# A change to a kernel

A Trainium2 kernel in Tile for eight cores. Each change is traced through the code before it is run; then its result is given, and at the end why.

## The inputs

From the reference program:

~~~python
kernel_name = 'mk_decoder_preln_d1_seqx_r8_41138e'
~~~

The reference program's inputs, by name, type and shape, before any split over the cores:

~~~text
x: bfloat16 [32, 64, 512]
ctx_1024: bfloat16 [32, 64, 128]
mask_SxS2_ff0: bfloat16 [64, 64]
L0_attn_in_proj_w: bfloat16 [18560, 512]
L0_attn_conv_w: bfloat16 [10240, 1, 4]
L0_attn_conv_b: bfloat16 [10240]
L0_attn_dt_bias: bfloat16 [128]
L0_attn_A_log: bfloat16 [128]
L0_attn_D: bfloat16 [128]
L0_attn_norm_w: bfloat16 [8192]
L0_attn_out_w: bfloat16 [512, 8192]
L0_ffn_A: bfloat16 [4, 16, 512]
L0_ffn_B: bfloat16 [4, 512, 16]
L0_ffn_Wr: bfloat16 [4, 512]
~~~

## The kernel

This version passes the check below.

~~~python
import concourse.bass as bass
from concourse import mybir
from concourse.masks import make_identity
AF = mybir.ActivationFunctionType
ALU = mybir.AluOpType
AX = mybir.AxisListType
BF = mybir.dt.bfloat16
F32 = mybir.dt.float32
CORES = ("core_a", "core_b", "hbm")
GROUPS = [list(range(8))]
EPS = 1e-5
def input_shard_spec():
    return {
        "x": (CORES, None, None),
        "ctx_1024": (CORES, None, None),
        "L0_attn_dt_bias": (CORES,),
        "L0_attn_A_log": (CORES,),
        "L0_attn_D": (CORES,),
        "L0_attn_norm_w": (CORES,),
        "L0_attn_out_w": (None, CORES),
    }
def kernel(tc, ins, outs):
    nc = tc.nc
    out = outs[0]
    x_in = ins["x"]
    w_in = ins["L0_attn_in_proj_w"]
    cw_in = ins["L0_attn_conv_w"]
    cb_in = ins["L0_attn_conv_b"]
    V, S, G, T = nc.vector, nc.scalar, nc.gpsimd, nc.tensor
    from contextlib import ExitStack
    with ExitStack() as es:
        cst = es.enter_context(tc.sbuf_pool(name="cst", bufs=1))
        wk = es.enter_context(tc.sbuf_pool(name="wk", bufs=2))
        prt = es.enter_context(tc.sbuf_pool(name="prt", bufs=1))
        raw_es = ExitStack()
        raw = raw_es.enter_context(tc.sbuf_pool(name="raw", bufs=1))
        pp = es.enter_context(tc.psum_pool(name="pp", bufs=2))
        def psA(shape, dt=F32, name="psA"):
            return pp.tile(shape, dt, tag="A", bufs=2, name=name)
        def psS(shape, dt=F32, name="psS"):
            return pp.tile(shape, dt, tag="S", bufs=2, name=name)
        x_raw = cst.tile([128, 2, 512], BF, name="x_raw")
        nc.sync.dma_start(out=x_raw[:], in_=x_in[:, :, :].rearrange("(q s) t c -> (s t) q c", q=2))
        pid = nc.sync.partition_id()
        w_raw = raw.tile([128, 18, 512], BF, name="w_raw")
        wdt_raw = raw.tile([16, 512], BF, name="wdt_raw")
        cw = cst.tile([128, 10, 4], BF, name="cw")
        cbBC = cst.tile([128, 2], BF, name="cbBC")
        ow_raw = raw.tile([128, 4, 1024], BF, name="ow_raw")
        nc.sync.dma_start(out=w_raw[:, 16, :], in_=w_in[bass.ds(pid * 128 + 16384, 128), :])
        nc.sync.dma_start(out=w_raw[:, 17, :], in_=w_in[bass.ds(pid * 128 + 17408, 128), :])
        wx = w_in[bass.ds(pid * 1024 + 8192, 1024), :].rearrange("(c p) h -> p c h", p=128)
        wz = w_in[bass.ds(pid * 1024, 1024), :].rearrange("(c p) h -> p c h", p=128)
        nc.sync.dma_start(out=w_raw[:, 8:12, :], in_=wx[:, 0:4, :])
        nc.sync.dma_start(out=wdt_raw[:], in_=w_in[bass.ds(pid * 16 + 18432, 16), :])
        nc.sync.dma_start(out=w_raw[:, 12:16, :], in_=wx[:, 4:8, :])
        nc.sync.dma_start(out=cw[:, 8, :], in_=cw_in[bass.ds(pid * 128 + 8192, 128), :, :].rearrange("p o k -> p (o k)"))
        nc.sync.dma_start(out=cw[:, 9, :], in_=cw_in[bass.ds(pid * 128 + 9216, 128), :, :].rearrange("p o k -> p (o k)"))
        nc.sync.dma_start(out=cw[:, 0:8, :], in_=cw_in[bass.ds(pid * 1024, 1024), :, :].rearrange("(c p) o k -> p c (o k)", p=128))
        nc.sync.dma_start(out=w_raw[:, 0:8, :], in_=wz)
        nc.sync.dma_start(out=cbBC[:, 0:1], in_=cb_in[bass.ds(pid * 128 + 8192, 128)].unsqueeze(1))
        nc.sync.dma_start(out=cbBC[:, 1:2], in_=cb_in[bass.ds(pid * 128 + 9216, 128)].unsqueeze(1))
        cbx = cst.tile([128, 8, 64], BF, name="cbx")
        V.memset(cbx[:], 0.0)
        for r in range(2):
            nc.sync.dma_start(out=cbx[64 * r:64 * r + 1, :, :],
                              in_=cb_in[bass.ds(pid * 1024, 1024)].rearrange("(c r d) -> r c d", r=2, d=64)[r:r + 1])
        nc.sync.dma_start(out=ow_raw[:], in_=ins["L0_attn_out_w"][:, :].rearrange("(c p) k -> p c k", p=128))
        dtb = cst.tile([128, 16], BF, name="dtb")
        alog = cst.tile([128, 16], BF, name="alog")
        dsk = cst.tile([128, 16], BF, name="dsk")
        for t_, nm in ((alog, "L0_attn_A_log"), (dtb, "L0_attn_dt_bias"), (dsk, "L0_attn_D")):
            S.dma_start(out=t_[:], in_=ins[nm][:].unsqueeze(0).broadcast_to([128, 16]))
        nw = cst.tile([128, 8], BF, name="nw")
        ctxr = cst.tile([128, 4, 128], BF, name="ctxr")
        msk = cst.tile([128, 64], BF, name="msk")
        fa = cst.tile([68, 512], BF, name="fa")
        fb = cst.tile([128, 4, 4, 16], BF, name="fb")
        nc.sync.dma_start(out=nw[:], in_=ins["L0_attn_norm_w"][:].rearrange("(c p) -> p c", p=128))
        for r in range(2):
            nc.sync.dma_start(out=ctxr[64 * r:64 * r + 64], in_=ins["ctx_1024"][:, :, :].rearrange("s t c -> t s c"))
        for r in range(2):
            nc.sync.dma_start(out=msk[64 * r:64 * r + 64], in_=ins["mask_SxS2_ff0"][:, :])
        nc.sync.dma_start(out=fa[0:64, :], in_=ins["L0_ffn_A"][:, :, :].rearrange("e r f -> (e r) f"))
        nc.sync.dma_start(out=fa[64:68, :], in_=ins["L0_ffn_Wr"][:, :])
        for e in range(4):
            nc.sync.dma_start(out=fb[:, :, e, :], in_=ins["L0_ffn_B"][e].rearrange("(c p) r -> p c r", p=128))
        ident = cst.tile([128, 128], BF, name="ident")
        make_identity(nc, ident[:])
        mhalf = cst.tile([128, 1], F32, name="mhalf")
        G.memset(mhalf[:], -0.5)
        trig = cst.tile([128, 128], BF, name="trig")
        G.memset(trig[:], 1.0)
        G.affine_select(out=trig[:], in_=trig[:], pattern=[[-1, 128]], compare_op=ALU.is_gt, fill=0.0, base=0, channel_multiplier=1)
        G.memset(trig[64:128, 0:64], 0.0)
        tri = cst.tile([128, 64], BF, name="tri")
        G.memset(tri[:], 1.0)
        for r in range(2):
            G.affine_select(out=tri[64 * r:64 * r + 64, :], in_=tri[64 * r:64 * r + 64, :], pattern=[[1, 64]],
                            compare_op=ALU.is_ge, fill=0.0, base=0, channel_multiplier=-1)
        onez = cst.tile([128, 64], BF, name="onez")
        G.memset(onez[:], 0.0)
        for r in range(2):
            G.memset(onez[64 * r:64 * r + 1, :], 1.0)
        XP, BP = [], []
        for b in range(1):
            t_ = cst.tile([128, 8, 8, 67], BF, name=f"xp{b}")
            G.memset(t_[:, :, :, 0:3], 0.0)
            XP.append(t_)
            t2 = cst.tile([128, 2, 8, 67], BF, name=f"bp{b}")
            G.memset(t2[:, :, :, 0:3], 0.0)
            BP.append(t2)
        es.enter_context(tc.manual_schedule(engines={mybir.EngineType.PE, mybir.EngineType.Activation, mybir.EngineType.DVE}))
        def ln_stats(src, n=128):
            st = wk.tile([n, 6], F32, tag="ln_st", name="ln_st")
            mv = wk.tile([n, 2], F32, tag="ln_mv", name="ln_mv")
            rs = wk.tile([n, 1], F32, tag="ln_rs", name="ln_rs")
            V.bn_stats(st[:], src)
            V.bn_aggr(mv[:], st[:])
            V.tensor_scalar(rs[:], mv[:, 1:2], EPS, None, op0=ALU.add)
            G.tensor_tensor(rs[:], rs[:], mhalf[0:n, :], op=ALU.pow)
            return mv, rs
        def ln_apply(src, dst, mv, rs):
            V.tensor_scalar(dst, src, mv[:, 0:1], rs[:, 0:1], op0=ALU.subtract, op1=ALU.mult)
        xn = raw.tile([128, 2, 512], BF, name="xn")
        snd = [raw.tile([128, 512], BF, name=f"snd{q}") for q in range(2)]
        xT = [cst.tile([128, 8, 4, 128], BF, name=f"xT{q}") for q in range(2)]
        lst = [ln_stats(x_raw[:, q, :]) for q in range(2)]
        for q in range(2):
            ln_apply(x_raw[:, q, :], xn[:, q, :], *lst[q])
            tp = psA([128, 4, 128], BF, name="tp")
            for k in range(4):
                T.transpose(tp[:, k, :], xn[:, q, 128 * k:128 * k + 128], ident[:])
            V.tensor_copy(snd[q][:], tp[:].rearrange("p k t -> p (k t)"))
            with tc.collective(replica_groups=GROUPS, shared_outs=[xT[q][:]], sems=1) as cc:
                inc = cc.remote_dma_broadcast_einops(
                    xT[q][:].rearrange("p r k t -> p r (k t)"), snd[q][:],
                    remote_sem=cc.sems[0], repeat="R p c -> S p R c")
                cc.wait_inc(cc.sems[0], inc, acquire=[xT[q][:]])
        I2 = cst.tile([128, 64], BF, name="I2")
        V.tensor_tensor(I2[:], ident[:, 0:64], ident[:, 64:128], op=ALU.add)
        I4 = cst.tile([128, 32], BF, name="I4")
        V.tensor_tensor(I4[:], I2[:, 0:32], I2[:, 32:64], op=ALU.add)
        Aneg = cst.tile([128, 16], F32, name="Aneg")
        S.activation(Aneg[:], alog[:], AF.Exp)
        V.tensor_scalar(Aneg[:], Aneg[:], -1.0, None, op0=ALU.mult)
        WT = cst.tile([128, 4, 18, 128], BF, name="WT")
        WdT = cst.tile([128, 4, 16], BF, name="WdT")
        npr = [0]
        def wprep(c):
            tp = pp.tile([128, 4, 128], BF, tag=("A", "E")[npr[0] // 2 % 2], bufs=2, name="tp")
            for k in range(4):
                T.transpose(tp[:, k, :], w_raw[:, c, 128 * k:128 * k + 128], ident[:])
            if npr[0] % 2:
                S.copy(WT[:, :, c, :], tp[:])
            else:
                V.tensor_copy(WT[:, :, c, :], tp[:])
            npr[0] += 1
        for c in (16, 17, 8, 9, 10, 11):
            wprep(c)
        tp = psS([128, 4, 16], BF, name="tpd")
        for k in range(4):
            T.transpose(tp[:, k, :], wdt_raw[:, 128 * k:128 * k + 128], ident[0:16, 0:16])
        V.tensor_copy(WdT[:], tp[:])
        for c in (12, 13, 14, 15):
            wprep(c)
        dts, dAs = [], []
        def dtcalc(pc):
            pd = psS([128, 8, 16], F32, name="pd")
            for t in range(8):
                for k in range(4):
                    T.matmul(pd[:, t, :], xT[pc][:, t, k, :], WdT[:, k, :], start=(k == 0), stop=(k == 3))
            v = wk.tile([128, 8, 16], F32, name="dtv", bufs=1)
            V.tensor_tensor(v[:], pd[:], dtb[:].unsqueeze(1).broadcast_to([128, 8, 16]), op=ALU.add)
            dt = cst.tile([128, 8, 16], F32, name=f"dt{pc}")
            av = wk.tile([128, 8, 16], F32, name="dtav", bufs=1)
            V.scalar_tensor_tensor(av[:], v[:], -1.0, v[:], op0=ALU.mult, op1=ALU.max)
            S.activation(av[:], av[:], AF.Exp, scale=-1.0)
            S.activation(av[:], av[:], AF.Ln, bias=1.0)
            V.scalar_tensor_tensor(dt[:], v[:], 0.0, av[:], op0=ALU.max, op1=ALU.add)
            dA = cst.tile([128, 8, 16], BF, name=f"dA{pc}")
            V.tensor_tensor(dA[:], dt[:], Aneg[:].unsqueeze(1).broadcast_to([128, 8, 16]), op=ALU.mult)
            dts.append(dt)
            dAs.append(dA)
        cwf = cst.tile([128, 2, 4], F32, name="cwf")
        V.tensor_copy(cwf[:], cw[:, 8:10, :])
        cbf = cst.tile([128, 2], F32, name="cbf")
        dgx = cst.tile([128, 4, 8, 64], BF, name="dgx")
        for k in range(4):
            G.tensor_tensor(dgx[:, k], I2[:].unsqueeze(1).broadcast_to([128, 8, 64]),
                            cw[:, 0:8, k].unsqueeze(2).broadcast_to([128, 8, 64]), op=ALU.mult)
        triE = cst.tile([128, 64, 16], BF, name="triE")
        V.tensor_copy(triE[:], tri[:].unsqueeze(2).broadcast_to([128, 64, 16]))
        DI = cst.tile([128, 16, 64], BF, name="DI")
        G.tensor_tensor(DI[:], I2[:].unsqueeze(1).broadcast_to([128, 16, 64]),
                        dsk[:].unsqueeze(2).broadcast_to([128, 16, 64]), op=ALU.mult)
        OWT = cst.tile([128, 8, 4, 128], BF, name="OWT")
        nwf = cst.tile([128, 8], F32, name="nwf")
        def owprep():
            V.tensor_copy(nwf[:], nw[:])
            for c in range(8):
                tp = psS([128, 4, 128], BF, name="tp")
                for k in range(4):
                    T.transpose(tp[:, k, :], ow_raw[:, k, 128 * c:128 * c + 128], ident[:])
                V.tensor_scalar(OWT[:, c], tp[:], nwf[:, c:c + 1], None, op0=ALU.mult)
                yield
        bd = cst.tile([128, 4], BF, name="bd")
        msk4d = cst.tile([128, 64], BF, name="msk4d")
        kT = raw.tile([128, 16, 64], BF, name="kT")
        Kb = cst.tile([128, 16, 4, 64], BF, name="Kb")
        Vb = cst.tile([128, 32, 2, 17], BF, name="Vb")
        fAT = cst.tile([128, 4, 68], BF, name="fAT")
        fBT = cst.tile([64, 4, 128], BF, name="fBT")
        crep = raw.tile([64, 32, 4, 16], BF, name="crep")
        def attn_consts():
            for r in range(2):
                G.memset(bd[64 * r:64 * r + 64, :], 1.0)
                G.affine_select(out=bd[64 * r:64 * r + 64, :], in_=bd[64 * r:64 * r + 64, :], pattern=[[-16, 4]], compare_op=ALU.is_ge, fill=0.0, base=0, channel_multiplier=1)
                G.affine_select(out=bd[64 * r:64 * r + 64, :], in_=bd[64 * r:64 * r + 64, :], pattern=[[16, 4]], compare_op=ALU.is_ge, fill=0.0, base=15, channel_multiplier=-1)
            G.tensor_copy(crep[:], ctxr[0:64].rearrange("p s (g d) -> p (s g) d", d=16).unsqueeze(2).broadcast_to([64, 32, 4, 16]))
            G.memset(Vb[:], 0.0)
            for r in range(2):
                G.tensor_copy(Vb[64 * r:64 * r + 64, :, r, 0:16], ctxr[64 * r:64 * r + 64].rearrange("p s (g d) -> p (s g) d", d=16))
                G.memset(Vb[64 * r:64 * r + 64, :, r, 16:17], 1.0)
            V.tensor_scalar(msk4d[:], msk[:], 4.0, None, op0=ALU.mult)
            yield
            crepf = crep[:].rearrange("p a b d -> p (a b d)")
            for s in range(4):
                tp = psS([128, 4, 64], F32, name="tpk")
                for ct in range(4):
                    o_ = (s * 4 + ct) * 128
                    T.matmul(tp[:, ct, :], crepf[:, o_:o_ + 128], ident[0:64, 0:64], start=True, stop=True)
                V.tensor_copy(kT[:, 4 * s:4 * s + 4, :], tp[:])
                G.tensor_tensor(Kb[:, 4 * s:4 * s + 4], kT[:, 4 * s:4 * s + 4, :].unsqueeze(2).broadcast_to([128, 4, 4, 64]),
                                bd[:].unsqueeze(1).unsqueeze(3).broadcast_to([128, 4, 4, 64]), op=ALU.mult)
                yield
            tp = psS([128, 4, 68], BF, name="tpf")
            for k in range(4):
                T.transpose(tp[:, k, :], fa[:, 128 * k:128 * k + 128], ident[0:68, 0:68])
            V.tensor_copy(fAT[:], tp[:])
            yield
            tp = psS([64, 4, 128], BF, name="tpf2")
            for k in range(4):
                T.transpose(tp[:, k, :], fb[:, k].rearrange("p e r -> p (e r)"), ident[:])
            V.tensor_copy(fBT[:], tp[:])
            yield
        part = [prt.tile([128, 8, 512], BF, name="part0"), None]
        ev = [None, None]
        class Q:
            pass
        def mkq(qi):
            q = Q()
            q.pc, q.hf = qi // 2, qi % 2
            q.xT = xT[q.pc][:, 4 * q.hf:4 * q.hf + 4]
            q.xp, q.bp = XP[0], BP[0]
            q.dt = dts[q.pc][:, 4 * q.hf:4 * q.hf + 4]
            q.dA = dAs[q.pc][:, 4 * q.hf:4 * q.hf + 4]
            q.bc = wk.tile([128, 2, 512], BF, name="bc")
            q.sz = wk.tile([128, 8, 512], BF, name="sz", bufs=1)
            q.xs = wk.tile([128, 4, 1024], BF, name="xs", bufs=1)
            q.L = [None] * 4
            q.xdt = [None] * 4
            q.py = [None] * 4
            q.g = [None] * 4
            return q
        def inproj(q, c):
            ps = psA([128, 512], F32, name="pin")
            for k in range(4):
                T.matmul(ps[:], WT[:, k, c, :], q.xT[:, :, k, :], start=(k == 0), stop=(k == 3))
            return ps
        def do_bc(q):
            for b in range(2):
                ps = inproj(q, 16 + b)
                V.tensor_copy(q.bp[:, b, :, 3:67], ps[:].rearrange("p (s t) -> p s t", t=64))
            q.ac = []
            for b in range(2):
                ac = wk.tile([128, 8, 64], F32, name="bcac", bufs=2)
                V.tensor_scalar(ac[:], q.bp[:, b, :, 0:64], cwf[:, b, 0:1], None, op0=ALU.mult)
                for k in range(1, 4):
                    V.scalar_tensor_tensor(ac[:], q.bp[:, b, :, k:k + 64], cwf[:, b, k:k + 1], ac[:], op0=ALU.mult, op1=ALU.add)
                q.ac.append(ac)
        def do_bcsilu(q):
            for b in range(2):
                S.activation(q.bc[:, b, :], q.ac[b][:].rearrange("p s t -> p (s t)"), AF.Silu, bias=cbf[:, b:b + 1])
        def do_x(q, c):
            ps = inproj(q, 8 + c)
            S.copy(q.xp[:, c, :, 3:67], ps[:].rearrange("p (s t) -> p s t", t=64))
        def do_z(q, c):
            ps = inproj(q, c)
            S.activation(q.sz[:, c, :], ps[:], AF.Silu)
        def do_rh(q, t):
            rh = wk.tile([128, 64, 16], BF, name="rh")
            V.tensor_tensor(rh[:], triE[:], q.dA[:, t].unsqueeze(1).broadcast_to([128, 64, 16]), op=ALU.mult)
            return rh
        def do_e(q, t):
            rh = do_rh(q, t)
            L = wk.tile([128, 16, 64], BF, name="L", bufs=5)
            for e in range(2):
                pe = pp.tile([128, 32, 16], F32, tag="E", bufs=2, name="pe")
                T.matmul(pe[:], trig[:], rh[:, 32 * e:32 * e + 32, :], start=True, stop=True)
                S.activation(L[:, :, 32 * e:32 * e + 32], pe[:].rearrange("p i h -> p h i"), AF.Exp)
            q.L[t] = L
        def do_cb(q, t):
            pcb = psS([128, 64], F32, name="pcb")
            for s in range(2):
                o_ = t * 128 + s * 64
                T.matmul(pcb[64 * s:64 * s + 64, :], q.bc[:, 0, o_:o_ + 64], q.bc[:, 1, o_:o_ + 64], start=True, stop=True)
            cbm = wk.tile([128, 64], BF, name="cbm")
            V.tensor_tensor(cbm[:], pcb[:], tri[:], op=ALU.mult)
            L = q.L[t]
            V.tensor_tensor(L[:], L[:], cbm[:].unsqueeze(1).broadcast_to([128, 16, 64]), op=ALU.mult)
        def do_conv(q, t):
            pc_ = [pp.tile([128, 512], F32, tag=f"cv{r}", bufs=1, name=f"cv{r}") for r in range(2)]
            for s in range(2):
                for r in range(2):
                    T.matmul(pc_[r][64 * s:64 * s + 64, :], onez[64 * r:64 * r + 64, :],
                             cbx[64 * r:64 * r + 64].rearrange("p c d -> p (c d)"), start=True, stop=False, skip_group_check=True)
            for c in range(8):
                for k in range(4):
                    for r in range(2):
                        for s in range(2):
                            T.matmul(pc_[r][64 * s:64 * s + 64, 64 * c:64 * c + 64],
                                     q.xp[64 * r:64 * r + 64, c, 2 * t + s, k:k + 64],
                                     dgx[64 * r:64 * r + 64, k, c, :], start=False, stop=(k == 3), skip_group_check=True)
            for r in range(2):
                S.activation(q.xs[:, t].rearrange("p (c r d) -> p r c d", r=2, d=64)[:, r],
                             pc_[r][:].rearrange("p (c d) -> p c d", d=64), AF.Silu)
            xdt = wk.tile([128, 16, 64], BF, name="xdt")
            V.tensor_tensor(xdt[:], q.xs[:, t].rearrange("p (h d) -> p h d", d=64),
                            q.dt[:, t].unsqueeze(2).broadcast_to([128, 16, 64]), op=ALU.mult)
            q.xdt[t] = xdt
        def do_y(q, t):
            py = [pp.tile([128, 8, 64], F32, tag="E", bufs=2, name="py") for s in range(2)]
            xdt, L = q.xdt[t], q.L[t]
            for c in range(8):
                for kind in range(2):
                    for s in range(2):
                        for r in range(2):
                            h = 2 * c + r
                            sl = slice(64 * s, 64 * s + 64)
                            if kind == 0:
                                T.matmul(py[s][64 * r:64 * r + 64, c, :], xdt[sl, h, :], L[sl, h, :], start=True, stop=False, skip_group_check=True)
                            else:
                                T.matmul(py[s][64 * r:64 * r + 64, c, :], q.xs[sl, t, 64 * h:64 * h + 64], DI[sl, h, :], start=False, stop=True, skip_group_check=True)
            g = wk.tile([128, 8, 128], BF, name="g")
            for s in range(2):
                o_ = t * 128 + s * 64
                V.tensor_tensor(g[:, :, 64 * s:64 * s + 64], py[s][:], q.sz[:, :, o_:o_ + 64], op=ALU.mult)
            q.g[t] = g
        def do_out(q, t):
            g = q.g[t]
            pg = psS([128, 32], F32, name="pg")
            po = psS([128, 512], F32, name="po")
            for c in range(8):
                for j in range(4):
                    T.matmul(pg[32 * j:32 * j + 32, :], g[:, c, 32 * j:32 * j + 32], g[:, c, 32 * j:32 * j + 32],
                             start=(c == 0), stop=(c == 7), tile_position=(0, 32 * j), skip_group_check=True)
            for c in range(8):
                T.matmul(po[:], g[:, c, :], OWT[:, c].rearrange("p k m -> p (k m)"), start=(c == 0), stop=(c == 7))
            dsc = wk.tile([128, 32], BF, name="dsc")
            ss = wk.tile([128, 1], F32, name="ss")
            V.scalar_tensor_tensor(dsc[:], pg[:], 1.0, I4[:], op0=ALU.mult, op1=ALU.mult, accum_out=ss[:])
            V.tensor_scalar(ss[:], ss[:], 1.0 / 1024, EPS, op0=ALU.mult, op1=ALU.add)
            G.tensor_tensor(ss[:], ss[:], mhalf[:], op=ALU.pow)
            S.activation(part[q.pc][:, 4 * q.hf + t, :], po[:], AF.Copy, scale=ss[:, 0:1])
        reds = [None, None]
        def rscat(pc):
            red = wk.tile([128, 512], BF, name="red", bufs=2)
            with tc.collective(replica_groups=GROUPS, shared_outs=[red[:]], shared_ins=[part[pc][:]], sems=1) as cc:
                inc = cc.remote_dma_broadcast_einops(red[:], part[pc][:], remote_sem=cc.sems[0],
                                                     reduce="R p S c -> S p c", op=ALU.add)
                cc.wait_inc(cc.sems[0], inc, acquire=[red[:]], acquire_for_writing=[part[pc][:]])
            reds[pc] = red
        def tail(pc):
            red = reds[pc]
            x1 = wk.tile([128, 512], F32, name="x1", bufs=1)
            V.tensor_tensor(x1[:], red[:], x_raw[:, pc, :], op=ALU.add)
            qn = wk.tile([128, 512], BF, name="qn", bufs=1)
            st = ln_stats(x1[:])
            ln_apply(x1[:], qn[:], *st)
            yield
            tq = psS([128, 4, 128], BF, name="tq")
            for k in range(4):
                T.transpose(tq[:, k, :], qn[:, 128 * k:128 * k + 128], ident[:])
            qT = wk.tile([128, 4, 128], BF, name="qT", bufs=1)
            V.tensor_copy(qT[:], tq[:])
            yield
            x2 = wk.tile([128, 512], F32, name="x2", bufs=1)
            prs = [None] * 4
            pv = [None]
            def av(ct):
                pr = prs[ct]
                tpp = psA([128, 4, 128], BF, name="tpp")
                for j in range(4):
                    T.transpose(tpp[:, j, :], pr[:, 128 * j:128 * j + 128], ident[:])
                pT = wk.tile([128, 4, 128], BF, name="pT")
                S.copy(pT[:], tpp[:])
                return pT
            def av2(ct, pT):
                if ct % 2 == 0:
                    pv[0] = psS([128, 16, 17], F32, name="pv")
                for j in range(4):
                    hp = (ct % 2) * 4 + j
                    gidx = 2 * ct + j // 2
                    for s in range(2):
                        T.matmul(pv[0][64 * s:64 * s + 64, 2 * hp:2 * hp + 2, :], pT[:, j, 64 * s:64 * s + 64],
                                 Vb[:, (2 * pc + s) * 8 + gidx], start=True, stop=True, skip_group_check=True)
                if ct % 2 == 1:
                    b = ct // 2
                    rc = wk.tile([128, 16], F32, name="rc")
                    V.reciprocal(rc[:], pv[0][:, :, 16])
                    ob = wk.tile([128, 16, 16], F32, name="ob", bufs=1)
                    V.tensor_tensor(ob[:], pv[0][:, :, 0:16], rc[:].unsqueeze(2).broadcast_to([128, 16, 16]), op=ALU.mult)
                    V.tensor_tensor(x2[:, 256 * b:256 * b + 256], ob[:].rearrange("p h d -> p (h d)"), x1[:, 256 * b:256 * b + 256], op=ALU.add)
            def sc(ct):
                ps = [pp.tile([128, 4, 64], F32, tag=f"cv{r}", bufs=1, name=f"sc{r}") for r in range(2)]
                for r in range(2):
                    for s in range(2):
                        sl = slice(64 * s, 64 * s + 64)
                        T.matmul(ps[r][sl], ident[64 * r:64 * r + 64, 64 * r:64 * r + 64], msk4d[64 * r:64 * r + 64, :].unsqueeze(1).broadcast_to([64, 4, 64]), start=True, stop=False, skip_group_check=True)
                for r in range(2):
                    for s in range(2):
                        sl = slice(64 * s, 64 * s + 64)
                        T.matmul(ps[r][sl], qT[64 * r:64 * r + 64, ct, sl], Kb[64 * r:64 * r + 64, (2 * pc + s) * 4 + ct], start=False, stop=True, skip_group_check=True)
                mx = wk.tile([128, 8], F32, name="mx")
                sb = wk.tile([128, 8, 64], F32, name="sb", bufs=2)
                for r in range(2):
                    V.tensor_reduce(mx[:, 4 * r:4 * r + 4], ps[r][:], axis=AX.X, op=ALU.max)
                    V.tensor_tensor(sb[:, 4 * r:4 * r + 4], ps[r][:], mx[:, 4 * r:4 * r + 4].unsqueeze(2).broadcast_to([128, 4, 64]), op=ALU.subtract)
                pr = wk.tile([128, 512], BF, name="pr")
                S.activation(pr[:], sb[:].rearrange("p h t -> p (h t)"), AF.Exp, scale=0.25)
                prs[ct] = pr
            sc(0)
            yield
            sc(1)
            yield
            pT0 = av(0)
            yield
            sc(2)
            av2(0, pT0)
            yield
            pT1 = av(1)
            yield
            sc(3)
            av2(1, pT1)
            yield
            pT2 = av(2)
            yield
            av2(2, pT2)
            pT3 = av(3)
            yield
            av2(3, pT3)
            fn = wk.tile([128, 512], BF, name="fn", tag="qn", bufs=1)
            st = ln_stats(x2[:])
            ln_apply(x2[:], fn[:], *st)
            yield
            tq = psS([128, 4, 128], BF, name="tq")
            for k in range(4):
                T.transpose(tq[:, k, :], fn[:, 128 * k:128 * k + 128], ident[:])
            fT = wk.tile([128, 4, 128], BF, name="fT", tag="qT", bufs=1)
            V.tensor_copy(fT[:], tq[:])
            yield
            pm = psS([128, 68], F32, name="pm")
            for k in range(4):
                T.matmul(pm[:], fT[:, k, :], fAT[:, k, :], start=(k == 0), stop=(k == 3))
            lg = wk.tile([128, 8], F32, name="lg")
            V.memset(lg[:], -1e30)
            V.tensor_copy(lg[:, 0:4], pm[:, 64:68])
            m8 = wk.tile([128, 8], F32, name="m8")
            V.max(m8[:], lg[:])
            hs = wk.tile([128, 1], F32, name="hs")
            V.tensor_scalar(hs[:], m8[:, 0:1], m8[:, 1:2], -0.5, op0=ALU.add, op1=ALU.mult)
            th = wk.tile([128, 4], F32, name="th")
            S.activation(th[:], lg[:, 0:4], AF.Tanh, bias=hs[:, 0:1])
            sel = wk.tile([128, 4], F32, name="sel")
            V.tensor_scalar(sel[:], lg[:, 0:4], m8[:, 1:2], 2.0, op0=ALU.is_ge, op1=ALU.mult)
            V.scalar_tensor_tensor(th[:], th[:], 1.0, sel[:], op0=ALU.add, op1=ALU.mult)
            mg = wk.tile([128, 4, 16], BF, name="mg")
            V.tensor_tensor(mg[:], pm[:, 0:64].rearrange("p (e r) -> p e r", r=16), th[:].unsqueeze(2).broadcast_to([128, 4, 16]), op=ALU.mult)
            yield
            tm = psS([64, 128], BF, name="tm")
            T.transpose(tm[:], mg[:].rearrange("p e r -> p (e r)"), ident[:])
            mT = wk.tile([64, 128], BF, name="mT")
            V.tensor_copy(mT[:], tm[:])
            yield
            pdl = psS([128, 512], F32, name="pdl")
            T.matmul(pdl[:], mT[:], fBT[:].rearrange("p k m -> p (k m)"), start=True, stop=True)
            x3 = wk.tile([128, 512], BF, name="x3", bufs=2)
            V.tensor_tensor(x3[:], pdl[:], x2[:], op=ALU.add)
            with tc.collective(replica_groups=GROUPS, shared_outs=[ev[pc][:]], sems=1) as cc:
                inc = cc.remote_dma_broadcast_einops(ev[pc][:], x3[:], remote_sem=cc.sems[0], repeat="R p c -> S p R c")
                cc.wait_inc(cc.sems[0], inc, acquire=[ev[pc][:]])
            o4 = out[:, :, :].rearrange("(r q s) t c -> q (s t) r c", q=2, s=2)
            nc.sync.dma_start(out=o4[pc], in_=ev[pc][:])
        def step(gen, n=1):
            for _ in range(n):
                if gen is not None:
                    next(gen, None)
        def X(q, side=None, yo=None):
            do_bc(q)
            step(yo)
            for c in range(8):
                do_x(q, c)
                step(yo)
                if c % 2 == 1:
                    do_e(q, c // 2)
                step(side)
        def YO(q):
            do_y(q, 3)
            yield
            do_out(q, 2)
            yield
            do_out(q, 3)
            yield
        def Z(q, side=None):
            do_bcsilu(q)
            for c in range(8):
                do_z(q, c)
                if c >= 2 and c < 6:
                    do_cb(q, c - 2)
                step(side)
            do_conv(q, 0)
            do_conv(q, 1)
            do_y(q, 0)
            do_conv(q, 2)
            do_y(q, 1)
            do_out(q, 0)
            do_conv(q, 3)
            do_y(q, 2)
            do_out(q, 1)
        dtcalc(0)
        q0 = mkq(0)
        gw = iter(range(8))
        def wz_gen():
            V.tensor_copy(cbf[:], cbBC[:])
            for c in range(8):
                wprep(c)
                yield
        X(q0, side=wz_gen())
        ow = owprep()
        Z(q0, side=ow)
        step(ow, 9)
        ac = attn_consts()
        dtcalc(1)
        q1 = mkq(1)
        yo = YO(q0)
        X(q1, side=ac, yo=yo)
        step(ac, 9)
        raw_es.close()
        late = es.enter_context(tc.sbuf_pool(name="late", bufs=1, reuse_waits="tile"))
        part[1] = late.tile([128, 8, 512], BF, name="part1")
        for i in range(2):
            ev[i] = late.tile([128, 8, 512], BF, name=f"ev{i}")
        Z(q1)
        q2 = mkq(2)
        yo = YO(q1)
        X(q2, yo=yo)
        rscat(0)
        Z(q2)
        q3 = mkq(3)
        yo = YO(q2)
        tg = tail(0)
        step(tg, 2)
        X(q3, yo=yo, side=tg)
        Z(q3, side=tg)
        step(tg, 20)
        for _ in YO(q3):
            pass
        rscat(1)
        for _ in tail(1):
            pass
~~~

## The check

Each version is built for the chip and then run in the instruction-level simulator with its race detector on. The run must end, and the outputs must be finite and agree with the reference within bounds. A version can fail by a data race, a semaphore race, a deadlock, NaN or inf, wrong values, a read of memory that it has not written, or a refusal by the build. The simulator fills memory that was never written with NaN and refuses most reads of bytes that still belong to an earlier tile. Tile gives a tile its slot at its first write; tiles of one tag take their slots in the order in which the code first writes them, while other ready work may be reordered; a deadlock over slots is found when the kernel is built.

## Change 1, to the kernel above

~~~diff
--- before.py
+++ after.py
@@ -271,14 +271,16 @@
         def do_bc(q):
             for b in range(2):
                 ps = inproj(q, 16 + b)
-                V.tensor_copy(q.bp[:, b, :, 3:67], ps[:].rearrange("p (s t) -> p s t", t=64))
-            q.ac = []
+                S.copy(q.bp[:, b, :, 3:67], ps[:].rearrange("p (s t) -> p s t", t=64))
+            q.ac = [wk.tile([128, 8, 64], F32, name="bcac", bufs=2) for _ in range(2)]
+        def bcconv(q):
             for b in range(2):
-                ac = wk.tile([128, 8, 64], F32, name="bcac", bufs=2)
+                ac = q.ac[b]
                 V.tensor_scalar(ac[:], q.bp[:, b, :, 0:64], cwf[:, b, 0:1], None, op0=ALU.mult)
+                yield
                 for k in range(1, 4):
                     V.scalar_tensor_tensor(ac[:], q.bp[:, b, :, k:k + 64], cwf[:, b, k:k + 1], ac[:], op0=ALU.mult, op1=ALU.add)
-                q.ac.append(ac)
+                    yield
         def do_bcsilu(q):
             for b in range(2):
                 S.activation(q.bc[:, b, :], q.ac[b][:].rearrange("p s t -> p (s t)"), AF.Silu, bias=cbf[:, b:b + 1])
@@ -294,9 +296,9 @@
             return rh
         def do_e(q, t):
             rh = do_rh(q, t)
-            L = wk.tile([128, 16, 64], BF, name="L", bufs=5)
+            L = wk.tile([128, 16, 64], BF, name="L", bufs=6)
             for e in range(2):
-                pe = pp.tile([128, 32, 16], F32, tag="E", bufs=2, name="pe")
+                pe = pp.tile([128, 32, 16], F32, tag=f"cv{e}", bufs=1, name="pe")
                 T.matmul(pe[:], trig[:], rh[:, 32 * e:32 * e + 32, :], start=True, stop=True)
                 S.activation(L[:, :, 32 * e:32 * e + 32], pe[:].rearrange("p i h -> p h i"), AF.Exp)
             q.L[t] = L
@@ -310,7 +312,7 @@
             L = q.L[t]
             V.tensor_tensor(L[:], L[:], cbm[:].unsqueeze(1).broadcast_to([128, 16, 64]), op=ALU.mult)
         def do_conv(q, t):
-            pc_ = [pp.tile([128, 512], F32, tag=f"cv{r}", bufs=1, name=f"cv{r}") for r in range(2)]
+            pc_ = [pp.tile([128, 512], F32, tag=(f"cv{r}" if t % 2 == 0 else "E"), bufs=(1 if t % 2 == 0 else 2), name=f"cv{r}") for r in range(2)]
             for s in range(2):
                 for r in range(2):
                     T.matmul(pc_[r][64 * s:64 * s + 64, :], onez[64 * r:64 * r + 64, :],
@@ -325,7 +327,7 @@
             for r in range(2):
                 S.activation(q.xs[:, t].rearrange("p (c r d) -> p r c d", r=2, d=64)[:, r],
                              pc_[r][:].rearrange("p (c d) -> p c d", d=64), AF.Silu)
-            xdt = wk.tile([128, 16, 64], BF, name="xdt")
+            xdt = wk.tile([128, 16, 64], BF, name="xdt", bufs=5)
             V.tensor_tensor(xdt[:], q.xs[:, t].rearrange("p (h d) -> p h d", d=64),
                             q.dt[:, t].unsqueeze(2).broadcast_to([128, 16, 64]), op=ALU.mult)
             q.xdt[t] = xdt
@@ -496,41 +498,40 @@
             for _ in range(n):
                 if gen is not None:
                     next(gen, None)
-        def X(q, side=None, yo=None):
+        def X(q, fn=None, side=None):
+            fn = list(fn or [])
+            bg = None
+            def f(n=1):
+                for _ in range(n):
+                    if fn:
+                        fn.pop(0)()
+            f()
             do_bc(q)
-            step(yo)
+            bg = bcconv(q)
+            f(2)
             for c in range(8):
                 do_x(q, c)
-                step(yo)
+                step(bg)
+                step(side)
                 if c % 2 == 1:
+                    f(2)
                     do_e(q, c // 2)
-                step(side)
-        def YO(q):
-            do_y(q, 3)
-            yield
-            do_out(q, 2)
-            yield
-            do_out(q, 3)
-            yield
+            f(len(fn))
+            step(bg, 9)
         def Z(q, side=None):
             do_bcsilu(q)
-            for c in range(8):
-                do_z(q, c)
-                if c >= 2 and c < 6:
-                    do_cb(q, c - 2)
+            for t in range(4):
+                do_conv(q, t)
+                do_z(q, 2 * t)
                 step(side)
-            do_conv(q, 0)
-            do_conv(q, 1)
-            do_y(q, 0)
-            do_conv(q, 2)
-            do_y(q, 1)
-            do_out(q, 0)
-            do_conv(q, 3)
-            do_y(q, 2)
-            do_out(q, 1)
+                do_cb(q, t)
+                do_z(q, 2 * t + 1)
+                step(side)
+        def yo(q):
+            Y, O = (lambda t: (lambda: do_y(q, t))), (lambda t: (lambda: do_out(q, t)))
+            return [Y(0), Y(1), O(0), Y(2), O(1), Y(3), O(2), O(3)]
         dtcalc(0)
         q0 = mkq(0)
-        gw = iter(range(8))
         def wz_gen():
             V.tensor_copy(cbf[:], cbBC[:])
             for c in range(8):
@@ -543,8 +544,7 @@
         ac = attn_consts()
         dtcalc(1)
         q1 = mkq(1)
-        yo = YO(q0)
-        X(q1, side=ac, yo=yo)
+        X(q1, fn=yo(q0), side=ac)
         step(ac, 9)
         raw_es.close()
         late = es.enter_context(tc.sbuf_pool(name="late", bufs=1, reuse_waits="tile"))
@@ -553,19 +553,37 @@
             ev[i] = late.tile([128, 8, 512], BF, name=f"ev{i}")
         Z(q1)
         q2 = mkq(2)
-        yo = YO(q1)
-        X(q2, yo=yo)
+        X(q2, fn=yo(q1))
         rscat(0)
         Z(q2)
         q3 = mkq(3)
-        yo = YO(q2)
         tg = tail(0)
-        step(tg, 2)
-        X(q3, yo=yo, side=tg)
-        Z(q3, side=tg)
-        step(tg, 20)
-        for _ in YO(q3):
-            pass
+        X(q3, fn=yo(q2))
+        step(tg, 1)
+        do_bcsilu(q3)
+        do_conv(q3, 0)
+        for c in range(0, 3):
+            do_z(q3, c)
+        do_conv(q3, 1)
+        do_cb(q3, 0)
+        for c in range(3, 6):
+            do_z(q3, c)
+        do_cb(q3, 1)
+        do_conv(q3, 2)
+        do_z(q3, 6)
+        do_z(q3, 7)
+        do_y(q3, 0)
+        do_cb(q3, 2)
+        do_conv(q3, 3)
+        do_y(q3, 1)
+        do_out(q3, 0)
+        do_cb(q3, 3)
+        do_y(q3, 2)
+        do_out(q3, 1)
+        do_y(q3, 3)
+        do_out(q3, 2)
+        do_out(q3, 3)
         rscat(1)
+        step(tg, 30)
         for _ in tail(1):
             pass
~~~

### Trace

1. Hunks in order.
 - `do_bc`: the copy into `q.bp` moves from DVE to ACT. Both `bcac` tiles are made at once, and the tap arithmetic moves to a generator `bcconv` with 8 yields.
 - `do_e`: `L` goes from 5 to 6 bufs; `pe` moves from tag `E` to `cv0`/`cv1`.
 - `do_conv`: odd `t` uses two `E` slots, even `t` keeps `cv0`/`cv1`. `xdt` goes from 2 to 5 bufs.
 - `X`, `Z`, `yo`: all `do_y`/`do_out` of a quarter move into the next `X`; `YO` and `gw` go away.
 - Main body: the end of q3 is written out. `tail(0)` runs one step before it and the rest after `rscat(1)`.

2. SBUF space, bytes per partition.
 - `cst` adds to about 82,700 (largest: `WT` 18432, the two `xT` 16384, `xp0` 8576, `OWT` and `Kb` 8192 each). `prt` is 8192.
 - `wk` with `L` at 12288 and `xdt` at 10240 adds to about 77,400.
 - `raw` is 18432+1024+8192+2048+2048+2048+4096 = 37888.
 - Together they make about 206,200 against about 208 KiB. Roughly 6.6 KiB remain, and rounding small tiles to 32 bytes takes under 1 KiB. `late` (24576) replaces the larger `raw`. It fits.

3. PSUM space: tags A 2, S 2, E 2, cv0 1, cv1 1 make 8 banks. `pe` is 32*16*4 = 2048 bytes, one bank; an odd conv tile is 512 fp32, also one bank. The conditional gives `bufs` 1 for cv and 2 for E, agreeing with every other user of those tags.

4. New operand: `S.copy(q.bp[:, b, :, 3:67], ps...)` is ACT reading fp32 PSUM and writing bf16 SBUF, the same form as `do_x`. Columns 0:3 keep their zero memset. The WAR on the single `bp0` is against `bcconv` of the previous quarter, which `step(bg, 9)` at the end of `X` exhausts; Tile tracks the ACT-DVE dependency.

5. Is `bcac` complete before `do_bcsilu`? Each `b` yields 1+3 = 4 times, so 8 in all. The loop calls `step(bg)` 8 times, then `step(bg, 9)`. Trip c=0 writes `ac[0]` with tap 0; c=4 starts `ac[1]`; c=7 does its last tap. `Z` begins only afterwards. The next quarter's first write needs `ac[0]` of the last one released, which its `do_bcsilu` did. Two slots suffice.

6. `cbf` is written by the first `next` of `wz_gen`, which is X(q0) at c=0, before `do_bcsilu(q0)`. That generator gets 8 steps and runs `wprep(0..7)`, so `WT` columns 0..7 exist before any `do_z`.

7. Order in X(q1) with `yo(q0)` = Y0,Y1,O0,Y2,O1,Y3,O2,O3: `f()` gives Y0; `f(2)` Y1,O0; c=1 Y2,O1; c=3 Y3,O2; c=5 O3; c=7 nothing.
 - `g` (2 slots): Y0 and Y1 fill them, O0 frees one for Y2, O1 for Y3, and then O2, O3. The consumer always precedes the new writer.
 - `L` (6 slots): q0 holds 4; `do_e(q1,0)` comes after Y0..Y2 and `do_e(q1,1)` after Y3. There is no shortage.
 - `xdt` (5 slots): 4 are made in `Z`, all read by Y before the next `Z`. With the old 2, `Z` would have stuck; 5 closes that.

8. `sz` and `xs` have one buffer each. Q0's are written in Z(q0) and last read by Y3 in X(q1); Z(q1) then writes q1's. For q3, `do_conv(q3, 0)` and `do_z` follow X(q3), which contains all of `yo(q2)`. `xp0` is rewritten by `do_x` in X(q1) only after all four convs of Z(q0) were issued, and Tile orders ACT after those PE reads.

9. Could PSUM slots form a cycle, since PE, ACT and DVE keep written order? Walk Z:
 - conv(0) takes cv0/cv1, freed by the ACT Silu; conv(1) takes both E, freed by Silu; conv(2) cv again.
 - Y0 in the next X takes both E, freed by the DVE multiply into `g`; `do_e` takes cv0, freed by Exp, then cv1.
 - `wprep` in X(q0) takes E or A and frees it within the same call.
 Each holder's reader is written before the next claimant, so written order is itself a complete execution.
 - Tag S: `do_out` holds `pg` and `po` together; no other S tile is open across it. `pv` spans tail yields, but the rest of the tail no longer interleaves with `do_out`.

10. Accumulation in the moved conv: the `onez` matmul with `start=True` opens every 64-partition half of each bank before the taps. `pc_[r]` receives only row tile `64 * r`, so two row tiles do not meet in one bank, which the Trainium skill names as a `PSUM_COLLISION` case. In `do_y` bank `py[s]` receives only rows of `sl`. Changes of use pass through an ACT or DVE read.

11. Q3 written out: z 0..7 all precede `do_y(q3, 0)`. Pairs: conv0/cb0 before Y0, conv1/cb1 before Y1, conv2/cb2 before Y2, conv3/cb3 before Y3. Conv3 claims E after Y0's DVE readers and before Y1. `g` follows Y0,Y1,O0,Y2,O1,Y3,O2,O3, as in step 7.

12. `part[0]` rows 0..3 fill in X(q1) and 4..7 in X(q2), then `rscat(0)`. `part[1]` is assigned before Z(q1), filled in X(q3) and the q3 block, then `rscat(1)`. Complete both times.

13. Does the new collective order hurt? It becomes scatter 0, scatter 1, broadcast 0, broadcast 1, identical on all cores. Each has its own `sems=1`; `red` has 2 slots and `x3` 2. `tail(0)` first reads `reds[0]` at its first step, after `rscat(0)`. It has about 14 yields, so `step(tg, 30)` finishes it before `tail(1)` reuses `x1`, `x2`, `qn`. The internals of `tc.collective` are not printed.

14. `raw_es.close()` still follows X(q1) and `step(ac, 9)`; `attn_consts` has 7 yields, so `kT` and `crep` have no later user. `ow_raw` was drained by `step(ow, 9)`.

15. Weighing: no fault was found. The riskiest access is the odd conv in the `E` slots shared with `py`, closed by the Silu read and the multiply into `g` preceding each new claim. Next is the longer life of `xdt`, closed by `bufs=5`. The forecast is that the version passes.

Verdict before the run: it passes the check (chance of passing: 89 in 100).

### Result

The version passed the check.

## Why change 1 passed

A near version deadlocked:

~~~text
concourse.bass_interp.DeadlockException: Deadlock detected!
Tile xdt_997 (needed by I-998, InstTensorTensor from kernel.py::331) is waiting for a slot of tag 'xdt' (without tag= or offset=, a tile's tag is its name) of pool 'wk' (bufs=2); all of that tag's slots are held by xdt_660, xdt_829.
Tile tp_1023 (needed by I-1024, InstMatmult from kernel.py::204) is waiting for a slot of tag 'S' of pool 'pp' (bufs=2); all of that tag's slots are held by pcb_1011, tp_1005.
If the tiles on a line above must be live at the same time, raise bufs= for their tag or give some of them another tag.
[cut]
~~~

From that version to this one:

~~~diff
--- before.py
+++ after.py
@@ -297,5 +297,5 @@
         def do_e(q, t):
             rh = do_rh(q, t)
-            L = wk.tile([128, 16, 64], BF, name="L", bufs=5)
+            L = wk.tile([128, 16, 64], BF, name="L", bufs=6)
             for e in range(2):
                 pe = pp.tile([128, 32, 16], F32, tag=f"cv{e}", bufs=1, name="pe")
@@ -328,5 +328,5 @@
                 S.activation(q.xs[:, t].rearrange("p (c r d) -> p r c d", r=2, d=64)[:, r],
                              pc_[r][:].rearrange("p (c d) -> p c d", d=64), AF.Silu)
-            xdt = wk.tile([128, 16, 64], BF, name="xdt")
+            xdt = wk.tile([128, 16, 64], BF, name="xdt", bufs=5)
             V.tensor_tensor(xdt[:], q.xs[:, t].rearrange("p (h d) -> p h d", d=64),
                             q.dt[:, t].unsqueeze(2).broadcast_to([128, 16, 64]), op=ALU.mult)
~~~

The change could most easily have broken at `xdt`. The new `Z` runs `do_conv(q, t)` for t = 0..3, and each call writes a new `xdt` tile. The readers, `do_y`, come only in the next `X` through `fn=yo(q)`. Four `xdt` tiles are therefore live at the end of `Z`. `bufs=5` covers that peak. In the written-out q3 part, `do_y(q3, 0)` precedes `do_conv(q3, 3)`, so the peak there is lower.

The near version left the `xdt` tag at the pool default, `bufs=2`. Its message says `xdt_997` waits while `xdt_660` and `xdt_829` hold both slots, which are t = 2 of `Z(q0)` waiting on t = 0 and t = 1: the only `S` tiles named `tp` are those of `owprep`, which is stepped there. Their readers are written after the whole of `Z`. DVE is among the engines of `tc.manual_schedule`, so its later work stands behind the blocked `xdt` multiply. That includes the evacuations of `pcb_1011` and `tp_1005`, so tag `S` stays full and `tp_1023` waits. The second line follows from the first and closes the ring: PE, also under `tc.manual_schedule`, stops at that `owprep` transpose, before the `do_y` that would free an `xdt` slot. The deciding rule comes from the message and the stated slot rule: a tile needs a free slot at its first write, and a slot stays held until its readers are done.

The trace in hindsight. The forecast was right. Step 7 decided it: four `xdt` tiles made in `Z`, readers in the next `X`, and two slots not enough. The near run confirms its "With the old 2, `Z` would have stuck". The recounts agree: 206,192 bytes against about 208 KiB; 8 PSUM banks; 8 yields in `bcconv`, 14 in `tail`, 7 in `attn_consts`. The pass settles, for the build and simulator, the shared `E` and `cv` slots and the single-buffered `sz` and `xs`. Step 13 left the internals of `tc.collective` unseen; the pass shows the two scatters ahead of the two output broadcasts run clean in the simulator. A run on the chip: not run.

To carry over. When a reorder moves a tile's readers out of the loop that writes it and into a later phase, count the tiles of that tag live at the phase boundary and compare with its `bufs`.
